# A change to a kernel

A Trainium2 kernel in raw Bass. Each change is traced through the code before it is run; then its result is given, and at the end why.

## The kernel

This version passes the check below. Parts that the changes do not touch are left out, as marked.

~~~python
import concourse.bass as bass
from concourse import mybir
from contextlib import ExitStack
P = 128
N = 3125
NBLK = 25
NPAD = NBLK * P
DUMMY = NPAD - 1
E = 100000
NCH = 784
EP = NCH * P
CB = 4
NBAT = NCH // CB
NG = NBAT // 2
GE = 2 * CB * P
TR = NPAD + P
KT = 4
XW = 132
SUB = 28
NSAMP = NCH * P // SUB
BIG = 3.0e38
MAGIC = float(0x5f3759df)
EPS = 1e-5
# ... lines 24 to 29 left out
class Queues:
# ... lines 31 to 42 left out
    def wait(self, eng, after):
        for tok in after:
            if tok is None:
                continue
            if isinstance(tok, list):
                self.wait(eng, tok)
# ... lines 49 to 54 left out
    def op(self, eng, fn, *after):
        self.wait(eng, after)
        name = self.own[eng]
        self.count[name] += 1
        s = self.sems[name]
        self.q[eng].append(lambda e: fn(e).then_inc(s, 1))
        return (name, self.count[name])
    def dma(self, eng, name, fn, *after):
        self.wait(eng, after)
        self.count[name] += 16
        s = self.sems[name]
        self.q[eng].append(lambda e: fn(e).then_inc(s, 16))
        return (name, self.count[name])
    def dma_either(self, eng, name, cond, yes, no, *after):
        self.wait(eng, after)
        self.count[name] += 16
        s = self.sems[name]
        def go(e):
            with e.If(cond()):
                yes(e).then_inc(s, 16)
            with e.Else():
                no(e).then_inc(s, 16)
        self.q[eng].append(go)
        return (name, self.count[name])
# ... lines 79 to 85 left out
    def barrier(self):
        toks = [(n, c) for n, c in self.count.items() if c]
        for eng in self.q:
            self.wait(eng, toks)
# ... lines 90 to 94 left out
    def get(self, *shape, dt=F32):
        n = 1
        for s in shape:
            n *= s
        w = n if dt != BF16 else (n + 1) // 2
        w = (w + 7) // 8 * 8
        assert self.at + w <= self.words, (self.at, w)
        v = self.t[:, self.at:self.at + w]
        self.at += w
        if dt != F32:
            v = v.bitcast(dt)
        v = v[:, 0:n]
        if len(shape) == 2:
            v = v.rearrange("p (a b) -> p a b", b=shape[1])
        if len(shape) == 3:
            v = v.rearrange("p (a b c) -> p a b c", b=shape[1], c=shape[2])
        return v
def build(nc, A, out):
    with ExitStack() as ctx:
        Q = Queues(nc, ctx)
        op, dma = Q.op, Q.dma
        def sb(name, shape, dt=F32):
            return ctx.enter_context(nc.sbuf_tensor(name, [P] + shape, dt))
        def dram(name, shape, dt=F32):
            return nc.dram_tensor(name, shape, dt).ap()
        AW = 40400
        arena = Arena(sb("arena", [AW]), AW)
        PS = ctx.enter_context(nc.psum_tensor("PS", [P, 4096], F32))
        def bank(i, n=512):
            return PS[:, 512 * i:512 * i + n]
        ident = sb("ident", [P])
        ltri = sb("ltri", [P])
        iotaf = sb("iotaf", [P])
        pcol = sb("pcol", [1])
# ... lines 129 to 131 left out
        srcF = sb("srcF", [NCH])
# ... lines 133 to 135 left out
        hiF = sb("hiF", [NCH])
        idxG = sb("idxG", [NCH], I32)
        wcol = sb("wcol", [NG])
        d0I = sb("d0I", [NG], I32)
        flag = sb("flag", [2], I32)
        eF = sb("eF", [NCH])
        beta = sb("beta", [1])
        epsc = sb("epsc", [1])
        endI = sb("endI", [NBLK], I32)
        deg = sb("deg", [NBLK])
        has = sb("has", [NBLK])
        Mx = sb("Mx", [NBLK])
        Sx = sb("Sx", [NBLK])
        small = sb("small", [16, NBLK])
        W1ab = sb("W1ab", [2 * P])
        We = sb("We", [2 * P])
        cols = sb("cols", [8])
        wA = sb("wA", [2 * P])
        wB = sb("wB", [2 * P])
# ... lines 155 to 160 stand in the diff
        keepR = dram("keepR", (EP,), BF16)
        negR = dram("negR", (EP,), BF16)
        sampR = dram("sampR", (NSAMP,))
        ubR = dram("ubR", (NPAD + 1,))
        T0b = dram("T0b", (TR, 2 * P))
        keyR = dram("keyR", (EP,), I32)
# ... lines 167 to 177 stand in the diff
        H3 = dram("H3", (EP, P))
        s_ld = Q.sem("s_ld")
        s_st = Q.sem("s_st")
        s_init = Q.sem("s_init")
        s_g = Q.sem("s_g")
        def row(v, n):
            return v.rearrange("(a n) -> a n", a=1).to_broadcast([P, n])
        state = {"last": None}
        def step(eng, fn):
            state["last"] = op(eng, fn, state["last"])
            return state["last"]
        def load(fns, eng="sp", sem=s_ld):
            for fn in fns:
                tok = dma(eng, sem, fn, state["last"])
            state["last"] = [state["last"], tok]
            return tok
# ... lines 194 to 207 left out
        def bc(v, n=NBLK):
            return v.unsqueeze(1).to_broadcast([P, n, v.shape[1]])
        def bf(v, f=P):
            return v.unsqueeze(2).to_broadcast([P, v.shape[1], f])
        def flat(v):
            return v.rearrange("p a b -> p (a b)")
        PN = PS[:, 0:NPAD].rearrange("p (b f) -> p b f", f=P)
        def center(w, n, parts, c):
            step("dve", lambda e: e.tensor_reduce(small[0:parts, 6, c:c + 1], w, AX, ALU.add))
            step("dve", lambda e: e.tensor_scalar(small[0:parts, 7, c:c + 1], small[0:parts, 6, c:c + 1],
                                                  1.0 / n, None, ALU.mult))
            step("dve", lambda e: e.tensor_scalar(w, w, small[0:parts, 7, c:c + 1], None, ALU.subtract))
        def transposed(src, dst):
# ... lines 221 to 225 left out
            step("act", lambda e: e.activation(dst, PN, ACT.Copy))
        def product(pairs):
            def go(e):
                for b in range(NBLK):
                    for i, (t, w) in enumerate(pairs):
# ... lines 231 to 237 stand in the diff
                    for b in range(nb_):
# ... lines 239 to 246 stand in the diff
                e.tensor_scalar(h, v, -0.5, None, ALU.mult)
                return e.tensor_scalar(a.bitcast(I32), v.bitcast(I32), 1, None, ALU.logical_shift_right)
            steps = [guess, lambda e: e.tensor_scalar(rs.bitcast(I32), a.bitcast(I32), -1.0, MAGIC,
                                                      ALU.mult, ALU.add)]
# ... lines 251 to 261 left out
        def rstd_of(v, rs, n):
            step("dve", lambda e: e.tensor_scalar(v, v, 1.0 / n, EPS, ALU.mult, ALU.add))
            state["last"] = rsqrt(v, rs, small[:, 14, :], small[:, 15, :], state["last"])
# ... lines 265 to 285 left out
        def ring(name, n):
            if name not in ring_sems:
                ring_sems[name] = [Q.sem(f"{name}{i}") for i in range(n)]
            return ring_sems[name]
        def gather(sems, b, T, idx, dst, *after):
            s = sems[b % len(sems)]
            for c in range(CB):
                tok = dma("pool", s, lambda e, c=c: e.indirect_dma_start(
# ... lines 294 to 296 left out
        def pipeline(stages):
            last = max(lag for lag, _ in stages)
# ... lines 299 to 304 left out
        gs_sem, gx_sem = ring("gs", 10), ring("gx", 1)
        e_sem, s_sem, w_sem, k_sem = ring("le", 2), ring("lsr", 3), ring("lw", 3), ring("lk", 6)
        d_sem, t_sem = ring("ld", 3), ring("ltw", 3)
        o_sem, tab_sem = ring("so", 3), ring("tb", KT)
        tk = {}
        def g0(name, b):
            return tk.get((name, b))
        def put(name, b, tok):
            tk[(name, b)] = tok
            return tok
        def grow(v, g):
            return row(v[g * GE:(g + 1) * GE], GE)
        def backend(b, nh, psT, psB, s, Ob, H, rowsR, after_T, op0, op1, init, srcs=None):
            g, h0 = b // 2, (b % 2) * CB * P
# ... lines 319 to 325 left out
        def backend2(b, nh, psB, s, Ob, H):
# ... lines 327 to 335 left out
            put("so", b, dma("sp", o_sem[b % 3], lambda e: e.dma_start(
                H[b * CB * P:(b + 1) * CB * P, :].rearrange("(c p) f -> p c f", p=P), Ob[b % 3]), g0("O", b)))
        def rows_load(b, rowsR, R, n=4):
            if b % 2 == 0:
                g = b // 2
                put("kR", g, dma("sp", k_sem[g % n], lambda e: e.dma_start(rowsR[g % n], grow(R, g)),
# ... lines 342 to 344 left out
        unsorted = {}
        def sort_by_destination(dI, dFt, sFt, wI, dPf):
            L = Queues(nc, ctx, "f_")
            s_l, s_k, s_r = L.sem("f_l"), L.sem("f_k"), L.sem("f_r")
            for eng in Q.q:
                Q.wait(eng, [state["last"]])
# ... lines 351 to 371 left out
            for w in range(8):
# ... lines 373 to 375 left out
                def count(e, w=w):
                    s = L.sems[loop_sem]
                    with e.Fori(0, NCH) as j:
                        e.tensor_scalar(jk, keys, col[:, bass.ds(j, 1)], 0.0, ALU.is_lt, ALU.add,
                                        accum_out=rk[:, bass.ds(j, 1)]).then_inc(s, 1)
# ... lines 381 to 391 left out
            L.barrier()
# ... lines 393 to 411 left out
            L.barrier()
# ... lines 413 to 429 left out
            L.barrier()
# ... lines 431 to 433 left out
            L.barrier()
            Q.branch(L, lambda eng: unsorted[eng] > 0)
        def edge_features(n0, n, t, c0):
            src = A["ea64T"] if n == 64 else A["ea32T"]
            return (lambda: unsorted["sp"] > 0,
                    lambda e: e.dma_start(t, eTs[n0:n0 + n, c0:c0 + GE]),
                    lambda e: e.dma_start(t, src[:, c0:c0 + GE]))
        def edge_lists():
# ... lines 442 to 451 left out
            load([
                lambda e: e.dma_start(dI, A["dst"][1:EP + 1].rearrange("(p j) -> p j", j=NCH)),
                lambda e: e.dma_start(dP, A["dst"][0:EP].rearrange("(p j) -> p j", j=NCH)),
                lambda e: e.dma_start(sI, A["src"].rearrange("(p j) -> p j", j=NCH)),
                lambda e: e.dma_start(wI, A["edge_weight"].rearrange("(p j) -> p j", j=NCH)),
                lambda e: e.dma_start(xn[:, :, :], A["x"].rearrange("(b p) d -> p b d", p=P)),
                lambda e: e.dma_start(beta[:, :], row(A["L1_gnn_beta"], 1)),
                lambda e: e.dma_start(epsc[:, :], row(A["L1_gnn_eps"], 1)),
# ... lines 460 to 467 left out
            step("pe", lambda e: e.matmul(PS[:, 0:1], onesF[:, :], small[:, 0, 0:1], start=True, stop=True))
            step("dve", lambda e: e.tensor_copy(flag[:, 1:2], PS[:, 0:1]))
            mark = arena.at
            sort_by_destination(dI, dFt, sFt, wI, dPf)
            arena.at = mark
            samp = arena.get(SUB)
# ... lines 474 to 480 stand in the diff
                e.tensor_tensor(kt, dFt, dPf, ALU.is_equal)
                e.memset(zero, 0.0)
                e.memset(onep, 0.0)
                e.memset(samp, 0.0)
                return e.tensor_scalar(wI, wI, beta[:, 0:1], None, ALU.mult)
            step("dve", conv)
            def conv2(e):
                e.tensor_copy(kb, kt)
                e.tensor_copy(samp, dFt.rearrange("p (a b) -> p a b", b=SUB)[:, :, 0])
                return e.tensor_scalar(nb, kt, -1.0, BIG, ALU.add, ALU.mult)
# ... lines 491 to 497 stand in the diff
                lambda e: e.dma_start(wF.rearrange("(p j) -> p j", j=NCH), wI),
                lambda e: e.dma_start(keepR.rearrange("(p j) -> p j", j=NCH), kb),
                lambda e: e.dma_start(negR.rearrange("(p j) -> p j", j=NCH), nb),
                lambda e: e.dma_start(sampR.rearrange("(p j) -> p j", j=SUB), samp),
            ])
            dma("sp", s_init, lambda e: e.dma_start(T0b[NPAD:TR, :], zero[:, 0:2 * P]), state["last"])
            load([lambda e, i=i, t=t: e.dma_start(rows[0:112, i, :, :], t.rearrange("(t q p) -> q t p", q=112, p=P))
                  for i, t in enumerate((sF, dF, wF))] +
                 [lambda e: e.dma_start(sampB, row(sampR, NSAMP))])
            def tr_lists(e):
                for i in range(3):
                    for t in range(7):
                        o = 1024 * i + 112 * t + (64 if t >= 4 else 0)
                        ins = e.transpose(PS[:, o:o + 112], rows[0:112, i, t, :], ident[0:112, 0:112])
                return ins
            step("pe", tr_lists)
            def ev_lists(e):
                for i, d in enumerate((srcF, dstF, eF)):
                    e.tensor_copy(d[:, 0:448], PS[:, 1024 * i:1024 * i + 448])
# ... lines 517 to 522 left out
            for b in range(NBLK):
                step("dve", lambda e, b=b: e.tensor_scalar(junk, sampB, nodeid[:, b:b + 1], 0.0, ALU.is_le, ALU.add,
                                                           accum_out=small[:, 0, b:b + 1]))
# ... lines 526 to 533 left out
            def cnt28(e):
                for b in range(NBLK):
                    ins = e.tensor_scalar(junk[:, SUB * b:SUB * b + SUB], sub[:, b, :], nodeid[:, b:b + 1], 0.0, ALU.is_le, ALU.add,
                                          accum_out=small[:, 3, b:b + 1])
# ... lines 538 to 579 left out
        def L0_tables():
            Q.barrier()
            arena.reset()
            state["last"] = None
            xT = arena.get(NBLK, P)
            big = arena.get(NBLK, 2 * P)
# ... lines 586 to 603 left out
            table(xT, W1ba, 2 * P, T0b[0:NPAD, :], big)
        def L0_edges():
            Q.barrier()
# ... lines 607 to 609 left out
            eT = [arena.get(GE) for _ in range(2)]
            sR = [arena.get(GE) for _ in range(2)]
            wR = [arena.get(GE) for _ in range(2)]
            dR = [arena.get(GE) for _ in range(2)]
            kR = [arena.get(GE, dt=BF16) for _ in range(4)]
            Tw = [arena.get(2 * P) for _ in range(3)]
            OT = [arena.get(CB * P) for _ in range(2)]
            r1 = [arena.get(CB * P) for _ in range(2)]
            r2 = [arena.get(CB, P) for _ in range(2)]
            s1 = [arena.get(CB * P) for _ in range(2)]
            Ob = [arena.get(CB, P) for _ in range(2)]
            R2 = [arena.get(CB, P) for _ in range(2)]
            Sm = [arena.get(CB, P) for _ in range(6)]
# ... lines 623 to 631 stand in the diff
            rst = [arena.get(4 * CB) for _ in range(3)]
            nh_, na_ = arena.get(4 * CB), arena.get(4 * CB)
            mm = [arena.get(CB) for _ in range(4)]
            C2 = 2 * CB
            cb = [arena.get(C2) for _ in range(4)]
# ... lines 637 to 652 stand in the diff
            out_of_window = {}
            Q.q["pool"].append(lambda e: out_of_window.update(v=e.value_load(flag[0:1, 0:1], min_val=0,
                                                                             max_val=EP)))
            psC = PS[:, 0:1024]
            def L0_load(b):
                if b % 2 == 0:
                    g = b // 2
                    put("eT", g, Q.dma_either("sp", e_sem[g % 2], *edge_features(0, 64, eT[g % 2][0:64, :], g * GE),
                                              g0("C", b - 3)))
                    put("sR", g, dma("sp", s_sem[g % 2], lambda e: e.dma_start(sR[g % 2], grow(sF, g)), g0("S1", b - 3)))
                    put("wR", g, dma("sp", w_sem[g % 2], lambda e: e.dma_start(wR[g % 2], grow(wF, g)), g0("S", b - 3)))
                    put("dR", g, dma("sp", d_sem[g % 2], lambda e: e.dma_start(dR[g % 2], grow(dF, g)), g0("OT", b - 3)))
                    put("kR", g, dma("sp", k_sem[g % 4], lambda e: e.dma_start(kR[g % 4], grow(keepR, g)),
                                     g0("scan", b - 7)))
                    def window(e):
                        v = e.value_load(d0I[0:1, g:g + 1], min_val=0, max_val=NPAD - 1)
                        return e.dma_start(Tw[g % 3], T0b[bass.ds(v, P), :])
                    put("Tw", g, dma("sp", t_sem[g % 3], window, g0("C", b - 5)))
                put("gs", b, gather(gs_sem[0:NR], b, T0, srcI, Gs[b % NR], g0("T", b - NR)))
            def L0_outside(b):
# ... lines 673 to 675 left out
                def go(e):
                    with e.If(out_of_window["v"] > 0):
                        e.wait_ge(Q.sems[got[0]], got[1])
                        for c in range(CB):
                            e.indirect_dma_start(
                                out=Gs[b % NR][:, c, :], out_offset=None, in_=T0b[:, :],
                                in_offset=bass.IndirectOffsetOnAxis(ap=idxG[:, CB * b + c:CB * b + c + 1], axis=0),
                                compute_op=ALU.add).then_inc(Q.sems[x], 16)
                        e.wait_ge(Q.sems[x], 16 * CB * (b + 1))
# ... lines 685 to 687 left out
            def L0_OT(b):
                g, h0 = b // 2, b % 2 * CB * P
                put("OT", b, op("dve", lambda e: e.tensor_scalar(OT[b % 2], dR[g % 2][:, h0:h0 + CB * P],
                                                                 wcol[:, g:g + 1], None, ALU.is_equal),
                                g0("dR", g), g0("C", b - 2)))
            def L0_C(b):
                g, h0 = b // 2, b % 2 * CB * P
                def C(e):
                    for c in range(CB):
                        e.matmul(psC[:, c * 2 * P:(c + 1) * 2 * P], eT[g % 2][0:65, h0 + c * P:h0 + (c + 1) * P],
                                 We[0:65, :], start=True, stop=False)
                        ins = e.matmul(psC[:, c * 2 * P:(c + 1) * 2 * P], OT[b % 2][:, c * P:(c + 1) * P],
                                       Tw[g % 3], start=False, stop=True)
                    return ins
                put("C", b, op("pe", C, g0("eT", g), g0("OT", b), g0("Tw", g), g0("t", b - 1)))
            def L0_t(b):
                t = Gs[b % NR]
                put("t", b, op("dve", lambda e: e.tensor_tensor(flat(t), flat(t), psC, ALU.add),
                               g0("gs", b), g0("gx", b), g0("C", b)))
# ... lines 707 to 719 stand in the diff
            def L0_S2(b):
                g, h0 = b // 2, b % 2 * CB * P
                o = b % 2 * CB
                old = g0("RH", 2 * g - 7)
                def first(c):
                    return lambda e: e.tensor_tensor_reduce(jl[:, c, :], Sm[b % 6][:, c, :], ltri[:, :], 1.0, 0.0,
                                                            ALU.mult, ALU.add, cb[g % 4][:, o + c:o + c + 1])
                def largest(c):
                    r = slice(h0 + c * P, h0 + (c + 1) * P)
                    return lambda e: e.tensor_tensor_reduce(Vm[b % 2][:, c, :], Vm[b % 2][:, c, :], wR[g % 2][:, r],
                                                            1.0, -BIG, ALU.add, ALU.max,
                                                            mg[g % 4][:, o + c:o + c + 1])
                mine = [f(c) for c in range(CB) for f in (first, largest)]
                steps, tok = rs_steps(b - 1), None
                after = [g0("V", b), g0("wR", g), g0("S", b - 1), old]
                for k in range(max(len(steps), len(mine))):
                    if k < len(steps):
                        tok = op("dve", steps[k], tok or rs_after(b - 1))
                    if k < len(mine):
                        last = op("dve", mine[k], *after)
                put("S", b, last)
                if steps:
                    put("rs", b - 1, tok)
                    put("rs", b - 2, tok)
# ... lines 744 to 758 stand in the diff
                    for c in range(CB):
                        for hh in range(2):
                            i = 2 * (o + c) + hh
                            ins = e.activation(ja[:, 2 * c + hh, :], t[:, c, hh * P:(hh + 1) * P], ACT.Square,
                                               accum_out=var[g % 3][:, i:i + 1])
                    return ins
                put("sq", b, op("act", sq, g0("t", b), g0("rs", 2 * g - 5), g0("sq", b - 1)))
            def L0_ex(b):
                g, o = b // 2, b % 2 * CB
                def ex(e):
                    for c in range(CB):
                        ins = e.activation(Vm[b % 2][:, c, :], Vm[b % 2][:, c, :], ACT.Exp,
                                           bias=mm[b % 4][:, c:c + 1], accum_out=sg[g % 4][:, o + c:o + c + 1])
                    return ins
                put("ex", b, op("act", ex, g0("S3", b), g0("S", b), g0("RH", 2 * g - 7)))
# ... lines 774 to 788 left out
            def L0_A(b):
                if b % 2 == 0:
                    return
                g = b // 2
# ... lines 793 to 802 stand in the diff
                put("RH", b, op("dve", rh, tok, g0("ex", b)))
            def L0_Z(b):
                if b % 2 == 0:
# ... lines 806 to 823 stand in the diff
                                                          ALU.max), tok, g0("df", b - 2))
                put("df", b, op("dve", lambda e: e.tensor_tensor(DX, dm, bc(dmn[:, C2, :], C2 + 1), ALU.subtract),
                                tok, g0("mul", b - 2)))
            def L0_DX(b):
                if b % 2:
                    put("DX", b, op("act", lambda e: e.activation(DX, DX, ACT.Exp), g0("df", b)))
            def L0_mul(b):
# ... lines 831 to 833 left out
                def mul(e):
                    e.tensor_tensor(ds[:, 0:C2, :], DX[:, 0:C2, :], zz[:, :, 1, :], ALU.mult)
                    return e.tensor_tensor(ds[:, C2, :], DX[:, C2, :], ds[:, C2, :], ALU.mult)
                put("mul", b, op("dve", mul, g0("DX", b), g0("red", b - 2)))
                put("red", b, op("dve", lambda e: e.tensor_reduce(dsn[:, C2, :], ds.rearrange("p s n -> p n s"), AX,
                                                                  ALU.add), g0("mul", b)))
            def L0_D(b):
                o = b % 2 * C2
# ... lines 842 to 844 left out
            def L0_T(b):
                t = Gs[b % NR]
                def T(e):
# ... lines 848 to 858 left out
            def L0_scan(b):
                g, h0 = b // 2, b % 2 * CB * P
# ... lines 861 to 864 left out
            def L0_B(b):
                def B(e):
                    for c in range(CB):
                        e.transpose(bank(4)[:, c * P:(c + 1) * P], s1[b % 2][:, c * P:(c + 1) * P], ident[:, :])
                    for c in range(CB):
                        ins = e.transpose(bank(5)[:, c * P:(c + 1) * P], r2[b % 2][:, c, :], ident[:, :])
                    return ins
                put("B", b, op("pe", B, g0("scan", b), g0("r", b), g0("O", b - 1), g0("R2", b - 1)))
            def L0_OR(b):
                put("R2", b, op("act", lambda e: e.activation(flat(R2[b % 2]), bank(5), ACT.Copy),
                                g0("B", b), g0("SS", b - 2)))
                put("O", b, op("act", lambda e: e.activation(flat(Ob[b % 2]), bank(4), ACT.Copy),
                               g0("B", b), g0("so", b - 2)))
                put("so", b, dma("sp", o_sem[b % 2], lambda e: e.dma_start(
                    H0[b * CB * P:(b + 1) * CB * P, :].rearrange("(c p) f -> p c f", p=P), Ob[b % 2]), g0("O", b)))
            def L0_SS(b):
                def SS(e):
                    for c in range(CB):
                        ins = e.matmul(bank(6)[:, c * P:(c + 1) * P], Sm[b % 6][:, c, :], R2[b % 2][:, c, :],
                                       start=True, stop=True)
                    return ins
# ... lines 886 to 893 stand in the diff
                for c in range(CB):
                    k = CB * b + c
                    prev = tk.get(("tab", k - KT))
                    tok = dma("pool", tab_sem[k % KT], lambda e, c=c, k=k: e.indirect_dma_start(
                        out=tabs[k % KT], out_offset=bass.IndirectOffsetOnAxis(ap=iA[b % 10][:, c:c + 1], axis=0),
                        in_=X2[b % 3][:, c, :], in_offset=None, compute_op=ALU.add), g0("X", b), g0("S4", b), prev)
                    put("tab", k, tok)
                    toks.append(tok)
# ... lines 902 to 908 stand in the diff
            op("dve", lambda e: e.tensor_copy(Sx[:, :], DS[NG % 2][:, C2, :]), last)
        def L0_nodes():
            Q.barrier()
            arena.reset()
            state["last"] = None
            tk.clear()
# ... lines 915 to 921 stand in the diff
                  lambda e: e.dma_start(wA[:, P:2 * P], A["L0_gnn_upd_w2"][:, :]),
                  lambda e: e.dma_start(wB[:, 0:P], A["L0_gnn_upd_w1"][0:P, :]),
                  lambda e: e.dma_start(wB[:, P:2 * P], A["L0_gnn_upd_w1"][P:2 * P, :])] +
                 [lambda e, i=i, n=n: e.dma_start(v_[:, i, 0:P], row(A[n], P)) for i, n in enumerate(
                     ("L0_gnn_msg_b2", "L0_gnn_upd_b1", "L0_gnn_ln2_g", "L0_gnn_ln2_b", "L0_gnn_upd_b2"))])
            center(wB[:, 0:P], P, P, 0)
            center(wB[:, P:2 * P], P, P, 1)
# ... lines 929 to 944 stand in the diff
            step("dve", lambda e: e.tensor_tensor(Y, Y, PN, ALU.add))
            transposed(Y, aT)
            transposed(xn, xT)
            product([(xT, wB[:, 0:P]), (aT, wB[:, P:2 * P])])
            step("dve", lambda e: e.tensor_tensor(Y, PN, bc(v_[:, 1, 0:P]), ALU.add))
            ln_affine(Y, Z, v_[:, 2, 0:P], v_[:, 3, 0:P])
# ... lines 951 to 953 left out
            step("dve", lambda e: e.tensor_tensor(Y, PN, bc(v_[:, 4, 0:P]), ALU.add))
            step("dve", lambda e: e.scalar_tensor_tensor(out=Y, in0=xn[:, :, :], scalar=2.0, in1=Y,
                                                         op0=ALU.mult, op1=ALU.add))
            ln_plain(Y, Z)
        def L1_table():
            Q.barrier()
            arena.reset()
            Z = arena.get(NBLK, P)
            tX = arena.get(NBLK, XW)
            step("dve", lambda e: e.tensor_tensor(Z, xn[:, :, :], xn[:, :, :], ALU.mult))
            step("dve", lambda e: e.tensor_reduce(small[:, 0, :], Z, AX, ALU.add))
            step("dve", lambda e: e.tensor_scalar(small[:, 1, :], small[:, 0, :], 1e-35, None, ALU.max))
            state["last"] = rsqrt(small[:, 1, :], small[:, 2, :], small[:, 14, :], small[:, 15, :], state["last"])
            step("dve", lambda e: e.tensor_tensor(small[:, 2, :], small[:, 2, :], small[:, 0, :], ALU.mult))
            step("dve", lambda e: e.tensor_scalar(small[:, 2, :], small[:, 2, :], 1e-12, None, ALU.max))
            step("dve", lambda e: e.tensor_scalar(small[:, 3, :], Sx[:, :], 0.5, None, ALU.is_lt))
# ... lines 970 to 972 left out
            step("dve", lambda e: e.tensor_tensor(tX[:, :, 0:P], xn[:, :, :], bf(small[:, 4, :]), ALU.mult))
            step("dve", lambda e: e.memset(tX[:, :, P + 1:XW], 0.0))
            step("dve", lambda e: e.tensor_copy(tX[:, :, P], Mx[:, :]))
            load([lambda e: e.dma_start(T1.rearrange("(b p) d -> p b d", p=P), tX)])
        def L1_edges():
            Q.barrier()
            arena.reset()
            tk.clear()
            G = [arena.get(CB, XW) for _ in range(6)]
            kR = [arena.get(GE, dt=BF16) for _ in range(4)]
            s1 = [arena.get(1, CB * P) for _ in range(2)]
# ... lines 984 to 989 stand in the diff
            def L1_front(b):
                put("pm", b, op("dve", lambda e: e.tensor_tensor(pm[b % 4], eF[:, CB * b:CB * b + CB],
                                                                 G[b % 6][:, :, P], ALU.subtract),
                                g0("gs", b), g0("p", b - 4)))
                put("p", b, op("act", lambda e: e.activation(pp[b % 4], pm[b % 4], ACT.Exp), g0("pm", b), g0("D", b - 4)))
                G_ = G[b % 6][:, :, 0:P]
                put("D", b, op("dve", lambda e: e.tensor_tensor(G_, G_, bf(pp[b % 4]), ALU.mult), g0("p", b)))
                def T(e):
                    for c in range(CB):
                        ins = e.transpose(bank(b % 3)[:, c * P:(c + 1) * P], G[b % 6][:, c, 0:P], ident[:, :])
                    return ins
# ... lines 1001 to 1007 stand in the diff
            state["last"] = None
            tk.clear()
            F = arena.get(NBLK, P)
            Y = arena.get(NBLK, P)
            Z = arena.get(NBLK, P)
            xT = arena.get(NBLK, P)
            big = arena.get(NBLK, 2 * P)
            gather_ends(H1, P, F)
            step("dve", lambda e: e.tensor_tensor(F, F, bf(has[:, :]), ALU.mult))
            step("dve", lambda e: e.tensor_scalar(small[:, 0, 0:1], epsc[:, :], 2.0, None, ALU.add))
            step("dve", lambda e: e.scalar_tensor_tensor(out=Y, in0=xn[:, :, :], scalar=small[:, 0, 0:1], in1=F,
                                                         op0=ALU.mult, op1=ALU.add))
# ... lines 1020 to 1041 stand in the diff
            ja = arena.get(CB, 2 * P, dt=BF16)
            C4 = 4 * CB
# ... lines 1044 to 1066 stand in the diff
                t = G[b % 10]
                put("t", b, op("dve", lambda e: e.tensor_tensor(flat(t), flat(t), psC, ALU.add), g0("gs", b), g0("C", b)))
            def L2_sq(b):
                q, o, t = b // 4, b % 4 * CB, G[b % 10]
                def sq(e):
                    for c in range(CB):
                        ins = e.activation(ja[:, c, :], t[:, c, :], ACT.Square, accum_out=var[q % 3][:, o + c:o + c + 1])
                    return ins
                put("sq", b, op("act", sq, g0("t", b), g0("rs", 4 * q - 9), g0("sq", b - 1)))
            def L2_rstd(b):
# ... lines 1077 to 1079 left out
                tok = op("dve", lambda e: e.tensor_scalar(v, v, 1.0 / (2 * P), EPS, ALU.mult, ALU.add), g0("sq", b))
                tok = rsqrt(v, r, nh_, na_, tok, g0("T", b - 12))
                for k in range(4):
                    put("rs", b - k, tok)
# ... lines 1084 to 1087 left out
            def L2_T(b):
                t = G[b % 10]
                def T(e):
# ... lines 1091 to 1110 left out
        def L2_nodes_L3_table():
            Q.barrier()
# ... lines 1113 to 1115 left out
            F = arena.get(NBLK, 2 * P)
            Y = arena.get(NBLK, P)
            Z = arena.get(NBLK, P)
            xT = arena.get(NBLK, P)
# ... lines 1120 to 1153 left out
        def L3_edges():
            Q.barrier()
# ... lines 1156 to 1161 left out
            def L3_load(b):
                rows_load(b, kR, negR)
                put("gs", b, gather(gsem[0:6], b, T3, srcI, G[b % 6], g0("T", b - 6)))
            def L3_front(b):
                def T(e):
# ... lines 1167 to 1173 left out
        def L3_nodes():
            Q.barrier()
# ... lines 1176 to 1178 left out
            F = arena.get(NBLK, P)
            Y = arena.get(NBLK, P)
            Z = arena.get(NBLK, P)
            xT = arena.get(NBLK, P)
# ... lines 1183 to 1193 left out
            Q.barrier()
# ... lines 1195 to 1226 left out
def kernel(**inputs):
# ... lines 1228 to 1245 left out
    feed, A = {}, {}
    for name, v in arrays.items():
        feed[f"in_{name}"] = np.ascontiguousarray(v)
        A[name] = nc.dram_tensor(f"in_{name}", v.shape, mybir.dt.from_np(v.dtype), kind="ExternalInput").ap()
# ... lines 1250 to 1253 left out
~~~

## The check

Each version is built for the chip and then run in the instruction-level simulator with its race detector on. The run must end, and the outputs must be finite and agree with the reference within bounds. A version can fail by a data race, a semaphore race, a deadlock, NaN or inf, wrong values, a read of memory that it has not written, or a refusal by the build. The simulator fills memory that was never written with NaN and refuses most reads of bytes that still belong to an earlier tile.

## Change 1, to the kernel above

~~~diff
--- before.py
+++ after.py
@@ -155,6 +155,8 @@
         wC = sb("wC", [2 * P])
         wD = sb("wD", [2 * P])
         vec = sb("vec", [5, P])
+        wX = sb("wX", [2 * P], BF16)
+        wY = sb("wY", [2 * P], BF16)
         dF = dram("dF", (EP,))
         sF = dram("sF", (EP,))
         wF = dram("wF", (EP,))
@@ -167,11 +169,12 @@
         Rs = dram("Rs", (EP, 99))
         eTs = dram("eTs", (96, EP))
         srt = dram("srt", (3, EP + 1))
+        S32 = dram("S32", (P, EP), BF16)
         T0 = dram("T0", (NPAD, 2 * P))
         T1 = dram("T1", (NPAD, XW))
         T2 = dram("T2", (NPAD, 2 * P))
         T3 = dram("T3", (NPAD, P))
-        tabs = [dram(f"tab{k}", (TR, XW)) for k in range(KT)]
+        tabs = [dram(f"tab{k}", (TR, P)) for k in range(KT)]
         H0 = dram("H0", (EP, P))
         H1 = dram("H1", (EP, P))
         H2 = dram("H2", (EP, 2 * P))
@@ -231,7 +234,7 @@
                         ins = e.matmul(PN[:, b, :], t[:, b, :], w, start=(i == 0), stop=(i == len(pairs) - 1))
                 return ins
             step("pe", go)
-        def table(xT, w, width, T, big):
+        def table(xT, w, width, T, big, bias=None):
             for b0 in range(0, NBLK, 13):
                 nb_ = min(13, NBLK - b0)
                 def go(e, b0=b0, nb_=nb_):
@@ -239,8 +242,13 @@
                         ins = e.matmul(PS[:, b * width:(b + 1) * width], xT[:, b0 + b, :], w, start=True, stop=True)
                     return ins
                 step("pe", go)
-                step("act", lambda e, b0=b0, nb_=nb_: e.activation(
-                    flat(big)[:, b0 * width:(b0 + nb_) * width], PS[:, 0:nb_ * width], ACT.Copy))
+                if bias is None:
+                    step("act", lambda e, b0=b0, nb_=nb_: e.activation(
+                        flat(big)[:, b0 * width:(b0 + nb_) * width], PS[:, 0:nb_ * width], ACT.Copy))
+                else:
+                    step("dve", lambda e, b0=b0, nb_=nb_: e.tensor_tensor(
+                        big[:, b0:b0 + nb_, :], PS[:, 0:nb_ * width].rearrange("p (b f) -> p b f", f=width),
+                        bc(bias, nb_), ALU.add))
             load([lambda e: e.dma_start(T.rearrange("(b p) d -> p b d", p=P), big)])
         def rsqrt_steps(v, rs, h, a):
             def guess(e):
@@ -474,7 +482,7 @@
             rows = arena.get(3, 7, P)
             sampB = arena.get(NSAMP)
             junk = arena.get(NSAMP)
-            zero = arena.get(3 * TR)
+            zero = arena.get(TR)
             sub = arena.get(NBLK, SUB)
             onep = arena.get(1)
             def conv(e):
@@ -491,7 +499,7 @@
             step("dve", conv2)
             for k in range(KT):
                 dma("sp", s_init, lambda e, k=k: e.dma_start(
-                    tabs[k].rearrange("(p r) c -> p (r c)", p=P), zero[:, 0:TR // P * XW]), state["last"])
+                    tabs[k].rearrange("(p r) c -> p (r c)", p=P), zero[:, 0:TR]), state["last"])
             load([
                 lambda e: e.dma_start(dF.rearrange("(p j) -> p j", j=NCH), dFt),
                 lambda e: e.dma_start(sF.rearrange("(p j) -> p j", j=NCH), sFt),
@@ -623,9 +631,7 @@
             Vm = [arena.get(CB, P) for _ in range(2)]
             jl = arena.get(CB, P)
             ja = arena.get(2 * CB, P, dt=BF16)
-            X2 = [arena.get(CB, XW) for _ in range(3)]
-            cn = [arena.get(CB) for _ in range(8)]
-            aF = [arena.get(CB) for _ in range(2)]
+            X2 = [arena.get(CB, P) for _ in range(3)]
             mF = [arena.get(CB) for _ in range(2)]
             iA = [arena.get(CB, dt=I32) for _ in range(10)]
             var = [arena.get(4 * CB) for _ in range(3)]
@@ -637,16 +643,16 @@
             mg = [arena.get(C2) for _ in range(4)]
             sg = [arena.get(C2) for _ in range(4)]
             OL = arena.get(C2, P)
+            OA = arena.get(C2, NBLK)
             OH = arena.get(C2, NBLK)
             fst = arena.get(C2)
             RH = arena.get(C2, 2, NBLK)
             DM = [arena.get(C2 + 1, NBLK) for _ in range(2)]
             DS = [arena.get(C2 + 1, NBLK) for _ in range(2)]
             DX = arena.get(C2 + 1, NBLK)
+            op("dve", lambda e: e.tensor_copy(small[:, 11, :], deg[:, :]))
             op("dve", lambda e: e.memset(DM[0][:, C2, :], -BIG))
             op("dve", lambda e: e.memset(DS[0][:, C2, :], 0.0))
-            for x2 in X2:
-                op("dve", lambda e, x2=x2: e.memset(x2[:, :, P:XW], 0.0))
             for t in eT:
                 op("dve", lambda e, t=t: e.memset(t[64:65, :], 1.0))
             Q.barrier()
@@ -707,13 +713,9 @@
             def L0_S1(b):
                 g, h0 = b // 2, b % 2 * CB * P
                 def S(e):
-                    for c in range(CB):
-                        k = CB * b + c
-                        r = slice(h0 + c * P, h0 + (c + 1) * P)
-                        ins = e.tensor_scalar(Sm[b % 6][:, c, :], sR[g % 2][:, r], srcF[:, k:k + 1], 0.0,
-                                              ALU.is_equal, ALU.add, accum_out=cn[b % 8][:, c:c + 1])
-                    return ins
-                put("S1", b, op("dve", S, g0("sR", g), g0("SS", b - 6), g0("X", b - 8)))
+                    return e.tensor_tensor(Sm[b % 6], sR[g % 2][:, h0:h0 + CB * P].rearrange("p (c f) -> p c f", f=P),
+                                           bf(srcF[:, CB * b:CB * b + CB]), ALU.is_equal)
+                put("S1", b, op("dve", S, g0("sR", g), g0("SS", b - 6)))
             def L0_V(b):
                 put("V", b, op("act", lambda e: e.activation(flat(Vm[b % 2]), flat(Sm[b % 6]), ACT.Copy, bias=-BIG,
                                                              scale=BIG), g0("S1", b), g0("ex", b - 2)))
@@ -744,15 +746,12 @@
                 sl = slice(CB * b, CB * b + CB)
                 def S3(e):
                     e.tensor_scalar(mm[b % 4], mg[g % 4][:, o:o + CB], -1.0, None, ALU.mult)
-                    e.tensor_scalar(aF[b % 2], cb[g % 4][:, o:o + CB], 0.5, None, ALU.is_lt)
-                    return e.tensor_scalar(mF[b % 2], srcF[:, sl], pcol[:, 0:1], None, ALU.subtract)
+                    return e.scalar_tensor_tensor(out=mF[b % 2], in0=cb[g % 4][:, o:o + CB], scalar=float(EP),
+                                                  in1=srcF[:, sl], op0=ALU.mult, op1=ALU.add)
                 put("S3", b, op("dve", S3, g0("S", b), g0("ex", b - 4), g0("S4", b - 2)))
-            def L0_S3b(b):
-                put("S3b", b, op("dve", lambda e: e.tensor_tensor(mF[b % 2], mF[b % 2], aF[b % 2], ALU.mult),
-                                 g0("S3", b)))
             def L0_S4(b):
-                put("S4", b, op("dve", lambda e: e.tensor_scalar(iA[b % 10], mF[b % 2], pcol[:, 0:1], None, ALU.add),
-                                g0("S3b", b), g0("sc", b - 10)))
+                put("S4", b, op("dve", lambda e: e.tensor_scalar(iA[b % 10], mF[b % 2], pcol[:, 0:1], None, ALU.min),
+                                g0("S3", b), g0("sc", b - 10)))
             def L0_sq(b):
                 g, o, t = b // 2, b % 2 * CB, Gs[b % NR]
                 def sq(e):
@@ -793,10 +792,10 @@
                 sl = slice(C2 * g, C2 * g + C2)
                 def onehot(e):
                     e.tensor_tensor(OL, bc(iotaf[:, :], C2), bf(loF[:, sl]), ALU.is_equal)
-                    e.tensor_tensor(OH, bc(iotaf[:, 0:NBLK], C2), bf(hiF[:, sl], NBLK), ALU.is_equal)
+                    e.tensor_tensor(OA, bc(iotaf[:, 0:NBLK], C2), bf(hiF[:, sl], NBLK), ALU.is_equal)
                     return e.tensor_scalar(fst, cb[g % 4], 0.5, None, ALU.is_lt)
                 tok = op("dve", onehot, g0("Z", b - 2), g0("S", b), g0("RH", b - 2))
-                tok = op("dve", lambda e: e.tensor_tensor(OH, OH, bf(fst, NBLK), ALU.mult), tok)
+                tok = op("dve", lambda e: e.tensor_tensor(OH, OA, bf(fst, NBLK), ALU.mult), tok)
                 def rh(e):
                     e.tensor_tensor(RH[:, :, 0, :], OH, bf(mg[g % 4], NBLK), ALU.mult)
                     return e.tensor_tensor(RH[:, :, 1, :], OH, bf(sg[g % 4], NBLK), ALU.mult)
@@ -806,18 +805,23 @@
                     return
                 def Z(e):
                     for c in range(C2):
-                        ins = e.matmul(bank(7)[:, c * 50:(c + 1) * 50], OL[:, c, :],
-                                       RH[:, c, :, :].rearrange("p a b -> p (a b)"), start=True, stop=True)
+                        e.matmul(bank(7)[:, c * 50:(c + 1) * 50], OL[:, c, :],
+                                 RH[:, c, :, :].rearrange("p a b -> p (a b)"), start=True, stop=True)
+                    for c in range(C2):
+                        ins = e.matmul(counts, OL[:, c, :], OA[:, c, :], start=(c == 0), stop=(c == C2 - 1))
                     return ins
                 put("Z", b, op("pe", Z, g0("RH", b), g0("mul", b - 2)))
+            counts = bank(7)[:, 400:400 + NBLK]
             zz = bank(7, 50 * C2).rearrange("p (c t n) -> p c t n", t=2, n=NBLK)
             def L0_dm(b):
                 if b % 2 == 0:
                     return
                 g = b // 2
                 dm, dmn = DM[g % 2], DM[(g + 1) % 2]
-                tok = op("dve", lambda e: e.tensor_scalar(dm[:, 0:C2, :], zz[:, :, 1, :], 0.5, -BIG, ALU.is_lt,
-                                                          ALU.mult), g0("Z", b), g0("df", b - 4))
+                def empty(e):
+                    e.tensor_tensor(small[:, 11, :], small[:, 11, :], counts, ALU.add)
+                    return e.tensor_scalar(dm[:, 0:C2, :], zz[:, :, 1, :], 0.5, -BIG, ALU.is_lt, ALU.mult)
+                tok = op("dve", empty, g0("Z", b), g0("df", b - 4))
                 tok = op("dve", lambda e: e.tensor_tensor(dm[:, 0:C2, :], dm[:, 0:C2, :], zz[:, :, 0, :], ALU.add),
                          tok)
                 tok = op("dve", lambda e: e.tensor_reduce(dmn[:, C2, :], dm.rearrange("p s n -> p n s"), AX,
@@ -886,8 +890,7 @@
                 put("SS", b, op("pe", SS, g0("R2", b), g0("S1", b), g0("X", b - 1)))
             def L0_X(b):
                 def X(e):
-                    e.activation(X2[b % 3][:, :, P], cn[b % 8], ACT.Copy)
-                    return e.activation(X2[b % 3][:, :, 0:P], bank(6).rearrange("p (c f) -> p c f", f=P), ACT.Copy)
+                    return e.activation(flat(X2[b % 3]), bank(6), ACT.Copy)
                 put("X", b, op("act", X, g0("SS", b), g0("sc", b - 3)))
             def L0_scatter(b):
                 toks = []
@@ -902,7 +905,7 @@
                 put("sc", b, toks)
             pipeline([(9, L0_scatter), (8, L0_X), (3, L0_t), (8, L0_mul), (3, L0_V), (6, L0_T), (7, L0_B), (2, L0_C),
                       (2, L0_S1), (4, L0_ex), (6, L0_r), (7, L0_dm), (3, L0_S2), (7, L0_OR), (4, L0_rs), (6, L0_Z),
-                      (5, L0_D), (3, L0_S3b), (5, L0_A), (3, L0_S4), (7, L0_SS), (3, L0_sq), (7, L0_DX), (1, L0_OT),
+                      (5, L0_D), (5, L0_A), (3, L0_S4), (7, L0_SS), (3, L0_sq), (7, L0_DX), (1, L0_OT),
                       (6, L0_scan), (1, L0_outside), (0, L0_load)])
             last = g0("red", NBAT - 1)
             op("dve", lambda e: e.tensor_copy(Mx[:, :], DM[NG % 2][:, C2, :]), last)
@@ -915,7 +918,7 @@
             F = arena.get(NBLK, P)
             Y = arena.get(NBLK, P)
             Z = arena.get(NBLK, P)
-            tb = [arena.get(NBLK, XW) for _ in range(2)]
+            tb = [arena.get(NBLK, P) for _ in range(KT)]
             xT = arena.get(NBLK, P)
             aT = arena.get(NBLK, P)
             load([lambda e: e.dma_start(wA[:, 0:P], A["L0_gnn_msg_w2"][:, :]),
@@ -929,16 +932,12 @@
             center(v_[:, 1, 0:P], P, P, 2)
             gather_ends(H0, P, F)
             step("dve", lambda e: e.tensor_tensor(F, F, bf(has[:, :]), ALU.mult))
-            step("dve", lambda e: e.tensor_copy(small[:, 11, :], deg[:, :]))
-            tbs = ring("tbl", 2)
-            adds = {}
+            tbs = ring("tbl", KT)
+            loaded = [dma("sp", tbs[k], lambda e, k=k: e.dma_start(
+                tb[k], tabs[k][0:NPAD, :].rearrange("(b p) d -> p b d", p=P))) for k in range(KT)]
             for k in range(KT):
-                lt = dma("sp", tbs[k % 2], lambda e, k=k: e.dma_start(
-                    tb[k % 2], tabs[k][0:NPAD, :].rearrange("(b p) d -> p b d", p=P)), adds.get(k - 2))
-                def acc(e, k=k):
-                    e.tensor_tensor(F, F, tb[k % 2][:, :, 0:P], ALU.add)
-                    return e.tensor_tensor(small[:, 11, :], small[:, 11, :], tb[k % 2][:, :, P], ALU.add)
-                adds[k] = state["last"] = op("dve", acc, state["last"], lt)
+                state["last"] = op("dve", lambda e, k=k: e.tensor_tensor(F, F, tb[k], ALU.add),
+                                   state["last"], loaded[k])
             transposed(F, aT)
             product([(aT, wA[:, 0:P])])
             step("dve", lambda e: e.tensor_tensor(Y, bc(v_[:, 0, 0:P]), bf(small[:, 11, :]), ALU.mult))
@@ -984,6 +983,46 @@
             Ob = [arena.get(CB, P) for _ in range(3)]
             pm = [arena.get(CB) for _ in range(4)]
             pp = [arena.get(CB) for _ in range(4)]
+            eq, er = [arena.get(256) for _ in range(2)], [arena.get(256) for _ in range(2)]
+            e3 = [arena.get(3, 256, dt=BF16) for _ in range(2)]
+            raw = [t.rearrange("f (q c) -> (f q) c", q=4) for t in (eTs[64:96, :], A["ea32T"])]
+            cut = S32.rearrange("(k f) (q c) -> (f q) k c", f=32, q=4)
+            q_sem = ring("sS", 2)
+            def cut_load(b):
+                if b % 2 == 0:
+                    g = b // 2
+                    sl = slice(256 * g, 256 * g + 256)
+                    put("eq", g, Q.dma_either("sp", e_sem[g % 2], lambda: unsorted["sp"] > 0,
+                                              lambda e: e.dma_start(eq[g % 2], raw[0][:, sl]),
+                                              lambda e: e.dma_start(eq[g % 2], raw[1][:, sl]),
+                                              g0("r1", g - 2), g0("c1", g - 2)))
+            def cut_1(b):
+                if b % 2 == 0:
+                    g = b // 2
+                    put("c1", g, op("act", lambda e: e.activation(e3[g % 2][:, 0, :], eq[g % 2], ACT.Copy),
+                                    g0("eq", g), g0("sS", g - 2)))
+            def cut_r(b):
+                if b % 2 == 0:
+                    g = b // 2
+                    put("r1", g, op("dve", lambda e: e.tensor_tensor(er[g % 2], eq[g % 2], e3[g % 2][:, 0, :],
+                                                                     ALU.subtract), g0("c1", g), g0("c3", g - 2)))
+            def cut_2(b):
+                if b % 2 == 0:
+                    g = b // 2
+                    put("c2", g, op("act", lambda e: e.activation(e3[g % 2][:, 1, :], er[g % 2], ACT.Copy),
+                                    g0("r1", g)))
+            def cut_3(b):
+                if b % 2 == 0:
+                    g = b // 2
+                    put("c3", g, op("dve", lambda e: e.tensor_tensor(e3[g % 2][:, 2, :], er[g % 2], e3[g % 2][:, 1, :],
+                                                                     ALU.subtract), g0("c2", g)))
+            def cut_store(b):
+                if b % 2 == 0:
+                    g = b // 2
+                    sl = slice(256 * g, 256 * g + 256)
+                    dma("sp", q_sem[g % 2], lambda e: e.dma_start(cut[:, 0:3, sl], e3[g % 2]), g0("c3", g))
+                    put("sS", g, dma("sp", q_sem[g % 2], lambda e: e.dma_start(cut[:, 3, sl], e3[g % 2][:, 0, :]),
+                                     g0("c3", g)))
             def L1_load(b):
                 rows_load(b, kR, keepR)
                 put("gs", b, gather(gsem[0:6], b, T1, srcI, G[b % 6], g0("T", b - 6)))
@@ -1001,7 +1040,8 @@
                 put("T", b, op("pe", T, g0("D", b), g0("gs", b), g0("scan", b - 3)))
             pipeline([(4, lambda b: backend2(b, 1, bank(3), s1, Ob, H1)),
                       (3, lambda b: backend(b, 1, [bank(b % 3)], None, s1, Ob, H1, kR, g0("T", b), ALU.mult, ALU.add, 0.0)),
-                      (2, L1_front), (0, L1_load)])
+                      (2, L1_front), (2, cut_1), (3, cut_r), (4, cut_2), (5, cut_3), (6, cut_store),
+                      (0, cut_load), (0, L1_load)])
         def L1_nodes_L2_table():
             Q.barrier()
             arena.reset()
@@ -1020,22 +1060,35 @@
             ln_plain(Y, Z)
             W1 = A["L2_gnn_W1"]
             load([lambda e: e.dma_start(W1ab[:, :], W1[0:P, :]),
-                  lambda e: e.dma_start(wC[0:32, :], W1[P:P + 32, :]),
-                  lambda e: e.dma_start(wC[32:33, :], A["L2_gnn_b1"].rearrange("(a n) -> a n", a=1))] +
+                  lambda e: e.dma_start(wD[:, :], row(A["L2_gnn_b1"], 2 * P))] +
+                 [lambda e, k=k: e.dma_start(wC[32 * k:32 * k + 32, :], W1[P:P + 32, :]) for k in range(4)] +
                  [lambda e, i=i, n=n: e.dma_start(cols[:, 2 * i:2 * i + 2], A[n].rearrange("(h n) -> n h", n=P),
                                                   allow_slow_non_contiguous=True)
                   for i, n in enumerate(("L2_gnn_g1", "L2_gnn_be1"))])
             center(W1ab[:, :], 2 * P, P, 0)
-            center(wC[0:33, :], 2 * P, 33, 1)
+            center(wC[:, :], 2 * P, P, 1)
+            center(wD[:, :], 2 * P, P, 2)
+            cut = [arena.get(2 * P, dt=BF16) for _ in range(3)]
+            step("dve", lambda e: e.tensor_copy(cut[0], wC[:, :]))
+            step("dve", lambda e: e.tensor_tensor(wC[:, :], wC[:, :], cut[0], ALU.subtract))
+            step("dve", lambda e: e.tensor_copy(cut[1], wC[:, :]))
+            step("dve", lambda e: e.tensor_tensor(cut[2], wC[:, :], cut[1], ALU.subtract))
+            def stacks(e):
+                e.tensor_copy(wX[0:96, :], cut[0][0:96, :])
+                e.tensor_copy(wX[96:128, :], cut[1][96:128, :])
+                e.tensor_copy(wY[0:32, :], cut[2][0:32, :])
+                e.tensor_copy(wY[32:64, :], cut[1][32:64, :])
+                return e.tensor_copy(wY[64:96, :], cut[1][64:96, :])
+            step("dve", stacks)
             transposed(xn, xT)
-            table(xT, W1ab[:, :], 2 * P, T2, big)
+            table(xT, W1ab[:, :], 2 * P, T2, big, wD[:, :])
         def L2_edges():
             Q.barrier()
             arena.reset()
             tk.clear()
             G = [arena.get(CB, 2 * P) for _ in range(10)]
             kR = [arena.get(GE, dt=BF16) for _ in range(6)]
-            eT = [arena.get(GE) for _ in range(2)]
+            eT = [arena.get(GE, dt=BF16) for _ in range(2)]
             hT = [arena.get(2, CB * P) for _ in range(2)]
             s2 = [arena.get(2, CB * P) for _ in range(2)]
             Ob = [arena.get(CB, 2 * P) for _ in range(3)]
@@ -1044,23 +1097,21 @@
             var = [arena.get(C4) for _ in range(3)]
             rst = [arena.get(C4) for _ in range(3)]
             nh_, na_ = arena.get(C4), arena.get(C4)
-            for t in eT:
-                op("dve", lambda e, t=t: e.memset(t[32:33, :], 1.0))
-            Q.barrier()
             def L2_load(b):
                 rows_load(b, kR, keepR, 6)
                 if b % 2 == 0:
                     g = b // 2
-                    put("eT", g, Q.dma_either("sp", e_sem[g % 2], *edge_features(64, 32, eT[g % 2][0:32, :], g * GE),
-                                              g0("C", b - 3)))
+                    put("eT", g, dma("sp", e_sem[g % 2], lambda e: e.dma_start(eT[g % 2], S32[:, g * GE:(g + 1) * GE]),
+                                     g0("C", b - 3)))
                 put("gs", b, gather(gsem, b, T2, srcI, G[b % 10], g0("T", b - 10)))
             psC = PS[:, 0:1024]
             def L2_front(b):
                 g, h0 = b // 2, (b % 2) * CB * P
                 def C(e):
                     for c in range(CB):
-                        ins = e.matmul(psC[:, c * 2 * P:(c + 1) * 2 * P], eT[g % 2][0:33, h0 + c * P:h0 + (c + 1) * P],
-                                       wC[0:33, :], start=True, stop=True)
+                        o, r = psC[:, c * 2 * P:(c + 1) * 2 * P], slice(h0 + c * P, h0 + (c + 1) * P)
+                        e.matmul(o, eT[g % 2][:, r], wX[:, :], start=True, stop=False)
+                        ins = e.matmul(o, eT[g % 2][0:96, r], wY[0:96, :], start=False, stop=True)
                     return ins
                 put("C", b, op("pe", C, g0("eT", g), g0("t", b - 1)))
             def L2_t(b):
~~~

### Trace

1. The diff, hunk by hunk.
 - `wX`, `wY`: two SBUF bf16 [128,256]. `S32`: DRAM bf16 (128, EP). `tabs` narrow from 132 to 128 columns.
 - `table` gains `bias`, adding on DVE from PSUM.
 - `zero` shrinks to TR words; the tab-clearing DMA uses `zero[:, 0:TR]`.
 - L0: `cn`, `aF` go; `X2` narrows; `OA` is new; `small[:, 11, :]` is seeded from `deg`.
 - S1 becomes one `tensor_tensor`; S3b is removed; S3/S4 use multiply-add, then min.
 - OH is built from OA; Z adds a `counts` group in bank 7, columns 400 to 424; `empty` accumulates it.
 - X, SS and the scatter lose the count column; the pipeline list loses S3b.
 - L0_nodes: four `tb` tiles, four "tbl" semaphores.
 - L1_edges: `eq`, `er`, `e3`, semaphores "sS", six `cut_*` stages.
 - L1_nodes: `wC` replicated four times, split into bf16 parts, stacked; the bias goes through `wD`.
 - L2_edges: bf16 `eT` from S32, two matmuls per chunk.

2. Tab clearing. TR = 3200 + 128 = 3328, so r = 26 and 26·128 = 3328, which equals `zero[:, 0:TR]`. T0b needs only 256 columns. The printed uses fit.

3. Space. The two weights add 1 KiB per partition. The total cannot be formed exactly, since six tensor lines are left out. With plausible sizes for the names they must hold (`xn`, `onesF`, `nodeid`, three [NCH] arrays) the sum is about 211,200 bytes; the Trainium skill's SBUF page gives about 208 KiB (212,992) usable. It probably fits.
 The L0_edges arena: input rings 10,240 words; Tw through Sm 9,984; Vm, jl, ja, X2 3,584; small lists 352; OL, OA, OH, fst, RH 1,832; DM, DS, DX 1,160. That is 27,152. `gs_sem[0:NR]` on a ring of 10 suggests NR ≤ 10, giving at most 37,392 of 40,400, aside from any hidden allocation.

4. Scatter index. S3 gives `cb*EP + src`; S4 takes the min with `pcol`. For a first edge cb = 0 and src ≤ 3199. For a repeat the value is at least 100,352. The old formula sent repeats to `pcol`, and TR = NPAD + P leaves dump rows above NPAD; the old sums were right only if `pcol` lies there, so the min selects the same rows. The largest value is near 127·100,352 = 12.7M, below 2^24, hence exact. `mF` is guarded by `g0("S4", b - 2)`. The declaration is printed but the values of `pcol` are not.

5. Removed waits. `g0("X", b - 8)` protected only `cn`, which is gone. `Sm[b % 6]` is still protected by `g0("SS", b - 6)`; its other readers are V(b-6), awaited by S2(b-6), and S2(b-6) itself, awaited by S3(b-6), both waits earlier on the DVE queue. No loss.

6. Bank 7. Does the counts group disturb zz? Eight single matmuls end at column 400; each is complete before the `counts` group starts. The start at c = 0 clears written bits, not data, by the Trainium skill's PSUM page, and no zz matmul accumulates afterwards. Counts use columns 400 to 424 of 512. Z(b) waits mul(b-2), which follows `empty(b-2)`, so PE and DVE do not meet in the bank. OA is rewritten by `onehot`, which waits `g0("Z", b - 2)`. Closed.
 The running `small[:, 11, :]` sum: `empty(b)` waits Z(b), which waited mul(b-2) on DVE after the previous sum. The seed is before `Q.barrier()`. Whether `gather_ends` touches row 11 is left out.

7. L0_nodes. The four loads follow `Q.barrier()`, which waits every scatter semaphore. Each has its own semaphore and tile, and each add waits `loaded[k]`. The printed arena tiles sum to 9,600 + 12,800 + 6,400 = 28,800 words.

8. L1 shapes. EP/4 = 25,088 = 98·256, so g = 0..97 covers `cut` fully. `raw` gives 128 partitions, `eq` is 256 wide, and `cut[:, 0:3, sl]` is [128,3,256], matching `e3`. S32 rows become high, mid, low, high.

9. L1 ordering. A stage of lag L on batch b is emitted at step b + L; waits come from `tk` at emission, and a missing token is None, which `wait` skips (`if tok is None: continue`). With b = 2g: load at 2g, c1 at 2g+2, r1 at 2g+3, c2 at 2g+4, c3 at 2g+5, store at 2g+6.
 - Load(g) wants r1(g-2) at step 2g-1 and c1(g-2) at 2g-2: both present.
 - r1(g) wants c3(g-2) at 2g+1: present.
 - c1(g) wants sS(g-2), put at 2(g-2)+6 = 2g+2, the same step as c1(g). Which stage comes first?

10. The list reads `(2, L1_front), (2, cut_1), (3, cut_r), (4, cut_2), (5, cut_3), (6, cut_store)`. In list order cut_1 precedes cut_store. The loop body of `pipeline` is left out. Printed evidence: in L0, C(b) (lag 2) wants `g0("t", b - 1)`, emitted in the same step, and `L0_t` stands before `L0_C`; Z(b) wants mul(b-2), same step, and `L0_mul` stands before `L0_Z`; OR wants B(b), and B stands first. A reversed walk would break these. A sort by lag would satisfy them too, but the L0 list is interleaved as 9, 8, 3, 8, 3, 6, which points to plain list order.

11. By hand at g = 2, step 6: cut_1(4) runs first, `g0("sS", 0)` is None, and only `g0("eq", 2)` is awaited. Then cut_store(0) is emitted, reading `e3[0]` by two DMAs after c3(0). c1(2) writes `e3[0][:, 0, :]` on ACT. Can another path order them? eq(2) was issued at step 4 and waited r1(0) and c1(0), neither of which follows the store. Other ACT waits concern scan and `so` tokens; a completed output DMA says nothing about a different earlier DMA, as the Trainium skill's DMA page says completion is not FIFO per issuing engine. The sS token has no other waiter until the barrier.
 The same holds at g = 50 (step 102, sS(48) emitted at 102) and g = 97 (step 196). So ACT writes `e3[g % 2]` while the store of g-2 may be unissued or reading.

12. c2(g) and c3(g) rely on that same missing wait against the store, so planes 1 and 2 of `e3` are exposed too.

13. L2. wX holds w0 on rows 0 to 95 and w1 on 96 to 127; wY holds w2, w1, w1. The products are (x0+x1+x2)w0 + x0w1 + x0w2 + (x1+x2)w1: consistent. Both operands are bf16, partition starts are 0/32/64/96, and eT is awaited. The memset of row 32 goes together with its use. In `table`, DVE reads one PSUM input with `bc(bias, nb_)` of matching shape [128,13,256] then [128,12,256].

14. Weighing. The only fault met is the unordered store read of `e3` against c1 two groups later. It depends on emission following list order, which the printed lists support. It recurs for every g ≥ 2, and nothing else orders the accesses. The forecast is that the race detector reports it in the L1 edge phase.

Verdict before the run: it fails with a data race (chance of passing: 10 in 100).

### Result

The version failed with a data race.

~~~text
RaceCondition: Single-core race (core 0)
READ(arena) without proper synchronization with prior op WRITE(arena) which is Activation instruction #3647, but this READ is only synchronized with Activation instructions through #3645. The current op is SDMA packets on HWDGE queue of SP (qSPDynamicHW) engines 0,1,2,3,4,5,6,7,8,9,10,11,12,13,14,15 (#836 on engine 0).
Prior Instruction I-49611 : ACT Activation wait:S[le0]>=816 out=[dt.bfloat16@arena_set+17728:[[80800, 128], [1, 256]]] in=[dt.float32@arena_set+7840:[[40400, 128], [1, 256]], 0, 1, 0] func=ActivationFunctionType.Copy  update:S[s_act]++1
Current Instruction I-3718 :  SP DMACopy wait:S[s_dve]>=5156 out=[dt.bfloat16@S32_set:[[25088, 128], [3211264, 3], [1, 256]]] in=[dt.bfloat16@arena_set+17728:[[80800, 128], [256, 3], [1, 256]]] queue=qSPDynamicHW mode=Copy oob_is_err=True cce_op=AluOpType.bypass single_packet=False ant_dge_precooked=True  update:S[sS0]+=16
~~~

## Trying a fix

Step 11 found it: `[le0]>=816` is 784 from L0 plus 32, so #3647 is `cut_1` of g = 2, writing `e3[0]`; the `sS0` DMA is `cut_store` of g = 0. The list must run `cut_store` before `cut_1`, so that `g0("sS", g - 2)` finds its token.

~~~diff
--- before.py
+++ after.py
@@ -1041,5 +1041,5 @@
             pipeline([(4, lambda b: backend2(b, 1, bank(3), s1, Ob, H1)),
                       (3, lambda b: backend(b, 1, [bank(b % 3)], None, s1, Ob, H1, kR, g0("T", b), ALU.mult, ALU.add, 0.0)),
-                      (2, L1_front), (2, cut_1), (3, cut_r), (4, cut_2), (5, cut_3), (6, cut_store),
+                      (2, L1_front), (6, cut_store), (2, cut_1), (3, cut_r), (4, cut_2), (5, cut_3),
                       (0, cut_load), (0, L1_load)])
         def L1_nodes_L2_table():
~~~

At step 2g+2 the store of g-2 is now emitted first, so `c1` waits for both its DMAs; `r1`, `c2` and `c3` follow `c1`, covering planes 1 and 2. The store waits on `c3` from step 2g+1, already emitted, so no cycle arises. No space or semaphore is added. The remaining risk is a hidden fault in the bf16 L2 path or in the final values, which this run had not reached. Chance of passing: 85 in 100.

The patched version passed the check.

The pass confirms that list order decides whether the token exists, and that no later fault fails the check; the patched version was not run on a chip. The patch cures the race. "The list must run `cut_store` before `cut_1`" is too strong: `(5, cut_store)` placed after `cut_3` would put sS(g-2) at step 2g+1.

## Why change 1 failed

The rule comes from the code: a token not yet put when a wait is emitted is no wait, for `wait` skips None. Before the change `e3` and its store did not exist, so no earlier order on them was lost. A chip would be open to harm (not run): nothing makes the write on ACT wait for the store's reads, so S32 could receive group 2's values in group 0's columns.

The trace in hindsight. The forecast was right. Steps 9 to 11 decided it: "put at 2(g-2)+6 = 2g+2, the same step as c1(g)", then the list order that leaves the token None at g = 2. Some side remarks are wrong, and none bears on the verdict. Step 1 lists SS among the ops that lose the count column, but the diff leaves SS as it was. Step 11 says the other ACT waits concern scan and `so` tokens, but the printed `p` waits on pm and D and `c2` on r1; none of these follows the store. The same step says that a completed output DMA says nothing about a different earlier DMA; within one ring a later packet's write does come after an earlier packet's read, but no output DMA awaited on ACT before `c1` of g = 2 is issued after the store. Step 10 inferred the left-out `pipeline` loop; the failing run rules out a descending sort by lag, which would have emitted the store first. Step 3 guessed the sizes of left-out tensors, and step 4 the values of `pcol`; the patched version keeps both and passes, which settles the space and leaves the index sound in the simulator. Step 12 goes too far: below g = 97, c2(g) stands behind c1(g+1) on ACT, which waits for eq(g+1), and that load stands behind the store of g-2 on the SP queue. Both DMAs have 128 rows and spread over the same 16 engines, so by the ring order above the store has read before c2(g) and c3(g) write. By the printed waits planes 1 and 2 are open only at g = 97; the patched version covers them there too.

To carry over. When stages are added to a software pipeline whose waits look up tokens at emission, check, for each wait on an operation that exists, that its token is put at an earlier step, or earlier in the list of the same step. Otherwise the lookup returns None, which here is silently no wait, and the pair is safe only if something else orders it.
